# A change to a kernel

A Trainium2 kernel in raw Bass. Each change is traced through the code before it is run; then its result is given, and at the end why.

## The inputs

The reference program's inputs, by name, type and shape:

~~~text
x: float32 [1, 128, 256]
ctx_1024: float32 [1, 12544, 256]
mask_SxS2_ik0: int32 [128, 12544]
mask_BxSxS2_ff0: float32 [1, 128, 12544]
L0_xattn_W: float32 [256, 512]
L0_xattn_b: float32 [256]
L0_attn_ln_g: float32 [256]
L0_attn_ln_b: float32 [256]
L0_attn_W_qkv: float32 [256, 768]
L0_attn_b_qkv: float32 [768]
L0_attn_W_gate: float32 [256, 256]
L0_attn_b_gate: float32 [256]
L0_attn_W_proj: float32 [256, 256]
L0_attn_b_proj: float32 [256]
L0_ffn_Wg: float32 [8, 256]
L0_ffn_W1: float32 [8, 704, 256]
L0_ffn_W2: float32 [8, 704, 256]
L0_ffn_W3: float32 [8, 256, 704]
L1_xattn_w_sim: float32 [768]
L1_xattn_b_sim: float32 [1]
L1_xattn_W_qv: float32 [1024, 256]
L1_xattn_b_qv: float32 [256]
L1_attn_Wk: float32 [256, 256]
L1_attn_Wq: float32 [256, 256]
L1_attn_Wv: float32 [256, 256]
L1_attn_Wu: float32 [256, 256]
L1_attn_kln_w: float32 [16]
L1_attn_kln_b: float32 [16]
L1_attn_qln_w: float32 [16]
L1_attn_qln_b: float32 [16]
L1_ffn_ln_gamma: float32 [256]
L1_ffn_ln_beta: float32 [256]
L1_ffn_fc1_q: int32 [256, 1024]
L1_ffn_fc1_scales: float32 [2, 1024]
L1_ffn_fc1_bias: float32 [1024]
L1_ffn_fc2_q: int32 [1024, 256]
L1_ffn_fc2_scales: float32 [8, 256]
L1_ffn_fc2_bias: float32 [256]
L2_xattn_Wq: float32 [256, 256]
L2_xattn_bq: float32 [256]
L2_xattn_Wk: float32 [256, 256]
L2_xattn_bk: float32 [256]
L2_xattn_Wv: float32 [256, 256]
L2_xattn_bv: float32 [256]
L2_xattn_Wo: float32 [256, 256]
L2_xattn_bo: float32 [256]
L2_attn_Wq: float32 [256, 256]
L2_attn_Wk: float32 [256, 256]
L2_attn_Wv: float32 [256, 256]
L2_attn_Wo: float32 [256, 256]
L2_ffn_gate_w: float32 [8, 256]
L2_ffn_expert_bias: float32 [8]
L2_ffn_w_up: float32 [8, 1024, 256]
L2_ffn_w_down: float32 [8, 256, 1024]
L3_xattn_Wq: float32 [256, 256]
L3_xattn_Wk: float32 [256, 256]
L3_xattn_Wv: float32 [256, 256]
L3_xattn_Wo: float32 [256, 256]
L3_attn_q: float32 [256]
L3_attn_k: float32 [256]
L3_attn_log_decay: float32 [16]
L3_attn_norm_weight: float32 [256]
L3_attn_o_w: float32 [256, 256]
L3_ffn_gate_w: float32 [8, 256]
L3_ffn_wi_gate: float32 [8, 1024, 256]
L3_ffn_wi_up: float32 [8, 1024, 256]
L3_ffn_wo: float32 [8, 256, 1024]
~~~

## The kernel

This version passes the check below. Parts that the changes do not touch are left out, as marked.

~~~python
from contextlib import ExitStack
import numpy as np
import concourse.bass as bass
import concourse.mybir as mybir
F32 = mybir.dt.float32
F32R = mybir.dt.float32r
I32 = mybir.dt.int32
ALU = mybir.AluOpType
ACT = mybir.ActivationFunctionType
X = mybir.AxisListType.X
P = 128
D = 256
# ... lines 13 to 20 left out
CH = 2 * HC
# ... lines 22 to 31 left out
LAYERS = ["L0x", "L0a", "L0f", "L1x", "L1a", "L1f", "L2x", "L2a", "L2f", "L3x", "L3a", "L3f"]
FF = {"L0f": 704, "L2f": 1024, "L3f": 1024}
GATED = ("L0f", "L3f")
# ... lines 35 to 38 left out
PACKS = {
# ... lines 40 to 43 left out
    "L1a": dict(qkv=1536, proj=512, ln_w=512, ln_b=512),
    "L1f": dict(ln_g=256, ln_b=256, b1=1024, b2=256),
    "L2x": dict(wq=512, wk=512, wv=512, proj=512, bq=256, bk=2, bv=256, b_out=256),
    "L2a": dict(qkv=1536, proj=512),
    "L2f": dict(gate=16, bias=8),
    "L3x": dict(wq=512, wk=512, wv=512, proj=512),
    "L3a": dict(proj=512, q=256, k=256, log_decay=16, norm=256),
    "L3f": dict(gate=16),
# ... lines 52 to 56 left out
def stage_lists(layers):
# ... lines 58 to 61 left out
    for layer in layers:
        add(layer, **(NORM if layer != "L3a" else {"dve": ["var", "xn"], "pool": ["rstd"]}))
# ... lines 64 to 74 left out
        elif layer == "L1a":
# ... lines 76 to 80 left out
        elif layer == "L3a":
            add(layer, pe=["num_ps"], dve=["V", "var2"], pool=["rstd2"])
            add(layer, **TAIL)
        elif layer == "L1x":
            add(layer, dve=["A", "AT", "fold", "m", "max", "gmax", "bat", "total", "f", "fT"],
                pe=["AT_ps", "fold_ps", "m_ps", "hc_ps", "total_ps", "fT_ps", "out"], pool=["gmax"], act=["bat"])
        elif layer == "L1f":
            add(layer, **NORM2)
            add(layer, pe=["z_ps0", "z_ps1", "yT_ps0", "yT_ps1", "out"], dve=["z0", "z1", "yT0"],
                act=["y0", "y1", "yT1"])
        elif layer in ("L2x", "L3x"):
            add(layer, pe=["q_ps", "qT_ps"], dve=["q", "q4"])
            if layer == "L3x":
                add(layer, dve=["abs", "onep", "ln", "decays"], act=["e", "ln1p", "decay"])
            add(layer, **TAIL)
        elif layer == "L0f":
            add(layer, pe=["logit"], dve=["weights"])
        elif layer == "L2f":
            add(layer, pe=["logit"], dve=["logit", "weights", "var3"], act=["prob"], pool=["rstd3"])
        elif layer == "L3f":
            add(layer, pe=["logit", "pos", "tokens", "back"], dve=["logit", "onehot", "slots", "tokens", "weighted"],
                act=["prob", "tokens", "back"])
        add(layer, dve=["end"])
    return lists
TB = CH // P
PAIRS = NC * NP
KEY_UNITS = CH // (HC // 2)
VALUE_UNITS = TB // 2
TURNS = 2 * TB // 4
HR = P // 2
# ... lines 111 to 117 stand in the diff
RING = 3
def quad_turned(m):
    return m // 2 - 1 if m >= 2 and m % 2 == 0 else None
def emptied_by(u):
    return "act" if u[0] == "V" or u[0] == "T" and u[2] not in (0, 4) else "dve"
class Plan:
    def __init__(self, layer):
        self.steps = VALUE_STEPS[layer]
        self.kept = KEPT[layer]
        self.values = range(self.kept[0] + DIRECT[layer], VALUE_UNITS)
        units = [("K", 0, 0, nb) for nb in range(KEY_UNITS)] + [("V", 0, b) for b in self.values]
        units += [("K", 0, 1, nb) for nb in range(KEY_UNITS)]
        for m in range(PAIRS):
            units += [("T", m, g) for g in range(3)] + [self.values_of(m)] + [("T", m, g) for g in range(3, TURNS)]
            if quad_turned(m) is not None:
                units.append(("O", quad_turned(m)))
            units.append(self.keys_of(m))
        units.append(("O", PAIRS // 2 - 1))
        self.units = [u for u in units if u]
        self.at = {u: i for i, u in enumerate(self.units)}
        self.counts = {e: [0] for e in ("act", "dve")}
        for u in self.units:
            for e in self.counts:
                self.counts[e].append(self.counts[e][-1] + (emptied_by(u) == e))
    def values_of(self, m):
        c, j = divmod(m, NP)
        if c + 1 in (EARLY, NC) or j not in self.steps or self.steps[j] < self.kept[c + 1]:
            return None
        return ("V", c + 1, self.steps[j])
# ... lines 147 to 151 left out
HELD = [(c, b) for c in range(NC) for b in range(KEPT["L2x"][c])]
# ... lines 153 to 163 left out
def build(nc, a, layers=LAYERS):
    ctx = ExitStack()
    with ctx:
# ... lines 167 to 170 left out
        S4 = ctx.enter_context(nc.psum_tensor("S4", [P, 4, BANK], F32))
        T2 = ctx.enter_context(nc.psum_tensor("T2", [P, 2, BANK], F32))
        O2 = ctx.enter_context(nc.psum_tensor("O2", [P, 2, BANK], F32))
# ... lines 174 to 182 left out
        packs1_used = max(sum(PACKS[n].values()) for n in ("L2a", "L3x", "L3f"))
# ... lines 184 to 201 left out
        vv = arena[:, KD * CH:KD * CH + 2 * TB * D].rearrange("p (b t d) -> p b t d", b=2, t=TB)
# ... lines 203 to 237 left out
        def expert_up(b):
            m = 2 * KD * FF["L3f"]
            return [wide[:, 0:m], wide[:, 6144:6144 + m], arena[:, 4480:4480 + m],
                    sc[:, :, :].rearrange("p a n -> p (a n)")[:, 0:m]][b]
        def expert_down(b):
            m = 2 * KD * FF["L3f"]
# ... lines 244 to 252 left out
        def pk(layer, name, k=None):
# ... lines 254 to 273 left out
        rank, both = take(8), take(16)
# ... lines 275 to 298 left out
        L = {}
        def sems(layer, *names):
            L[layer] = {n: sem(f"{layer}_{n}") for n in names}
        for layer in layers:
# ... lines 303 to 309 left out
            elif layer in ("L2x", "L3x"):
                sems(layer, "ctx_in0", "ctx_in1", "mask_in", "mask_taken", "up_taken", "keys_in00", "keys_in01",
                     "keys_in10", "keys_in11", "s_ready", "s_taken", "p_ready", "t_ready", "t_dve", "t_act", "pv_done", "o_taken",
                     "delta", "alpha", "acc_taken", "finished", "early_in", "early_ready", "early_taken", "direct_ready", "direct_taken",
                     "held_in")
            elif layer == "L1f":
                sems(layer, "q_in")
            elif layer == "L3f":
# ... lines 318 to 340 left out
        def _(sp):
# ... lines 342 to 356 left out
            else:
                load_early_weights("L2x", L["L0x"]["wv_in"])
# ... lines 359 to 371 left out
            def load_expert(e):
                s = L["L3f"]
# ... lines 374 to 382 left out
            def load_early(of):
# ... lines 384 to 386 left out
                if of == "L3x":
                    sp.wait_ge(L["L2x"]["s_taken"], 4 * PAIRS)
                    load_early_weights(of, s["early_in"])
            for i, layer in enumerate(layers):
                prev = layers[i - 1] if i else None
                if layer == "L0x":
# ... lines 393 to 395 left out
                    for c in range(NC):
                        for half, part in enumerate(("first", "second")):
# ... lines 398 to 406 left out
                elif layer == "L1x":
# ... lines 408 to 440 left out
                    load_early("L2x")
                elif layer in ("L2x", "L3x"):
                    s = L[layer]
                    plan = PLANS[layer]
                    def load_mask(c):
                        dst = mask_in.bitcast(I32) if layer == "L2x" else mask_in
                        sp.dma_start(dst, a[f"mask_{layer}"][c]).then_inc(s["mask_in"], 16)
                    sp.wait_ge(s["early_ready"], VALUE_UNITS)
# ... lines 449 to 453 left out
                    def load_held(c):
                        n, units = HELD.index((c, 0)), plan.kept[c]
# ... lines 456 to 460 left out
                        sp.dma_start(vv[:, c % 2, 0:2 * units, :].rearrange("p (u t) d -> p u (t d)", t=2),
                                     held_out[:, n:n + units]).then_inc(s["held_in"], 16)
                    if plan.kept[0]:
# ... lines 464 to 479 left out
                    for c in range(NC):
                        if c:
                            sp.wait_ge(s["mask_taken"], c)
                            load_mask(c)
                            if plan.kept[c]:
# ... lines 485 to 491 left out
                    if layer == "L2x":
                        sp.wait_ge(s["t_ready"], plan.at["K", NC - 1, 1, KEY_UNITS - 1] + 1)
                        load_early("L3x")
                    else:
                        need(sp, "pe", f"{layer}.q_ps")
                        sp.dma_start(packs[1][:, 0:sum(PACKS["L3f"].values())], a["pack_L3f"]).then_inc(pack_in[1], 16)
# ... lines 498 to 504 left out
                elif layer == "L1f" and i == 0:
                    load_quantised(layer)
                elif layer == "L3f":
# ... lines 508 to 534 left out
                if i + 1 < len(layers) and layers[i + 1] != "L3f" and (layers[i + 1] in FF or layers[i + 1] == "L1f"):
# ... lines 536 to 542 left out
                if i + 2 < len(layers) and layers[i + 1] not in ("L1x", "L2x", "L3x") and layers[i + 2] != "L3f":
                    load_pack(layers[i + 2])
            need(sp, "dve", f"{layers[-1]}.end")
            sp.dma_start(a["out"], x[:, :]).then_inc(stored, 16)
            sp.wait_ge(stored, 16)
        @block.gpsimd
        def _(pool):
            def power(layer, stage, of, t, out):
                need(pool, "dve", f"{layer}.{of}")
                done("pool", nc.gpsimd.tensor_tensor(out, t, minus_half[:, 0:t.shape[1]], ALU.pow), f"{layer}.{stage}")
            nc.gpsimd.memset(minus_half[:, :], -0.5).then_inc(filled, 1)
            pool.wait_ge(filled, 1)
            for layer in layers:
                power(layer, "rstd", "var", mv[:, 1:2], rstd)
                if layer in ("L0a", "L1f"):
                    power(layer, "rstd2", "var2", mv[:, 1:2], rstd)
                elif layer == "L3a":
                    power(layer, "rstd2", "var2", mv[:, 1:2], rstd)
                elif layer == "L2f":
                    power(layer, "rstd3", "var3", mv[:, 1:2], rstd)
                elif layer == "L1x":
                    need(pool, "dve", f"{layer}.max")
                    done("pool", nc.gpsimd.partition_all_reduce(gmax, row_max, P, bass.bass_isa.ReduceOp.max),
                         f"{layer}.gmax")
        @block.tensor
        def _(pe):
            mm = nc.tensor.matmul
            def transposes(out, src, n, w=P):
                for t in range(n):
                    last = nc.tensor.transpose(out[0:w, t * P:(t + 1) * P], src[:, t * w:(t + 1) * w], ident)
                return last
            def product(out, lhsT, rhs, n=KD):
# ... lines 575 to 582 stand in the diff
                if b == 0:
                    pe.wait_ge(s["early_in"], 48 if of == "L3x" else 32)
                if free:
                    pe.wait_ge(s["early_taken"], free)
                for t in (2 * b, 2 * b + 1):
                    half, at = divmod(t, TB // 2)
                    for k in range(KD):
                        last = mm(bank[:, (t % 2) * D:(t % 2 + 1) * D], ctx_in[:, half, k, at * P:(at + 1) * P],
                                  early_wv[:, k, :], start=(k == 0), stop=(k == KD - 1))
                last.then_inc(s["early_ready"], 1)
            def after(n, bank, free=0):
                s = L["L0x"]
                if n == 0:
                    pe.wait_ge(s["held_taken"], len(PASSING))
                if free:
                    pe.wait_ge(s["after_taken"], free)
                c, b = AFTER[n]
                chunk = ctx_in if c == NC - 1 else sc[:, 0:2, :].rearrange("p h (k n) -> p h k n", k=KD)
                for t in (2 * b, 2 * b + 1):
                    part, at = divmod(t, TB // 2)
                    for k in range(KD):
                        last = mm(bank[:, (t % 2) * D:(t % 2 + 1) * D], chunk[:, part, k, at * P:(at + 1) * P],
                                  early_wv[:, k, :], start=(k == 0), stop=(k == KD - 1))
                last.then_inc(s["after_ready"], 1)
            def late(n, bank):
                s = L["L0x"]
                c, b = LATE[n]
                halves = L["L1x"]
                if c == 0:
                    pe.wait_ge(halves["ctx_in0"], 16)
                    if 2 * b + 1 >= TB // 2:
                        pe.wait_ge(halves["ctx_in1"], 16)
                for t in (2 * b, 2 * b + 1):
                    part, at = divmod(t, TB // 2)
                    for k in range(KD):
                        last = mm(bank[:, (t % 2) * D:(t % 2 + 1) * D], ctx_in[:, part, k, at * P:(at + 1) * P],
                                  early_wv[:, k, :], start=(k == 0), stop=(k == KD - 1))
                last.then_inc(s["late_ready"], 1)
            def direct(layer, i, bank):
                s = L[layer]
                b = KEPT[layer][0] + i
                for half in range(KD):
                    pe.wait_ge(s[f"ctx_in{half}"], 16)
                for t in (2 * b, 2 * b + 1):
                    part, at = divmod(t, TB // 2)
                    for k in range(KD):
                        last = mm(bank[:, (t % 2) * D:(t % 2 + 1) * D], ctx_in[:, part, k, at * P:(at + 1) * P],
                                  early_wv[:, k, :], start=(k == 0), stop=(k == KD - 1))
                last.then_inc(s["direct_ready"], 1)
            def norm(layer):
                if layer == "L3a":
                    return
                if layer == "L0a":
                    after(0, S4[:, 2])
                    warm(T2[:, 0], 3)
                elif layer == "L2a":
                    early("L3x", 1, O2[:, 1])
                    warm(T2[:, 0], 3)
# ... lines 641 to 654 stand in the diff
                elif layer != layers[0]:
                    warm(T2[:, 0], 11)
                need(pe, "dve", f"{layer}.xn")
                done("pe", transposes(T2[:, 0], xn, KD), f"{layer}.xnT")
            def norm2(layer):
                if layer == "L0a":
# ... lines 661 to 669 stand in the diff
                done("pe", transposes(T2[:, 1], x2, KD), f"{layer}.x2T_ps")
            def tail(layer, wait):
                if layer == "L2x":
# ... lines 673 to 678 stand in the diff
                    warm(S4[:, 0], wait)
                if layer == "L2a":
                    pe.wait_ge(L["L3x"]["early_taken"], 5)
                need(pe, "dve", f"{layer}.o")
                done("pe", transposes(T2[:, 1], x2, KD), f"{layer}.oT_ps")
                need(pe, "dve", f"{layer}.oT")
                if layer == "L2a":
                    pe.wait_ge(L["L3x"]["early_taken"], 6)
                done("pe", product(O2[:, 0, 0:D], oT, pk(layer, "proj", KD)), f"{layer}.out")
            def qkv(layer, src, wait):
                w = pk(layer, "qkv", KD)
                if layer == "L2a":
                    pe.wait_ge(L["L3x"]["early_taken"], 1)
                elif layer == "L0a":
                    pe.wait_ge(L["L0x"]["after_taken"], 3)
                product(S4[:, 0], src, w[:, :, 0:2 * D])
                done("pe", product(S4[:, 1, 0:D], src, w[:, :, 2 * D:3 * D]), f"{layer}.qkv_ps")
                if layer == "L0a":
                    after(3, T2[:, 1])
# ... lines 698 to 704 stand in the diff
                warm(S4[:, 2], wait)
                need(pe, "dve", f"{layer}.qk")
                done("pe", transposes(T2[:, 0], work, 2 * KD), f"{layer}.qkT_ps")
            def heads_products(layer, stage):
                for b in range(4):
                    done("pe", mm(S4[:, b], halfT[:, b // 2, :], blk[:, 4 * b:4 * b + 4, :], start=True, stop=True),
                         f"{layer}.{stage}{b}")
            def cross(layer):
                s = L[layer]
                plan = PLANS[layer]
                wq, wk, wv = (pk(layer, n, KD) for n in ("wq", "wk", "wv"))
                def bank_free(u):
                    if plan.at[u] >= RING:
                        v = plan.units[plan.at[u] - RING]
                        pe.wait_ge(s[f"t_{emptied_by(v)}"], plan.emptied(v))
                def key_unit(c, hf, nb):
                    u = ("K", c, hf, nb)
                    pe.wait_ge(s[f"ctx_in{nb // 2}"], 16 * (c + 1))
                    bank_free(u)
                    for k in range(KD):
                        last = mm(ring(plan, u)[:, 0:HC // 2], wk[:, k, hf * P:(hf + 1) * P],
                                  ctx_in[:, nb // 2, k, (nb % 2) * (HC // 2):(nb % 2 + 1) * (HC // 2)],
                                  start=(k == 0), stop=(k == KD - 1))
                    last.then_inc(s["t_ready"], 1)
                def value_unit(c, b):
                    u = ("V", c, b)
                    pe.wait_ge(s[f"ctx_in{(2 * b + 1) // (TB // 2)}"], 16 * (c + 1))
                    bank_free(u)
                    for t in (2 * b, 2 * b + 1):
# ... lines 734 to 738 left out
                def scores(m, half):
                    c, j = divmod(m, NP)
                    if j % (NP // 2) == 0:
                        pe.wait_ge(s[f"keys_in{j // (NP // 2)}{half}"], KEY_COPIES * 16 * (c + 1))
                    if m or half:
                        pe.wait_ge(s["s_taken"], 4 * m + 2 * half)
                    for n0, n1 in ((0, BANK), (BANK, HC)):
                        for i in range(2):
                            own = slice(HR * i, HR * (i + 1))
                            last = mm(S4f[:, i * 2 * BANK + n0:i * 2 * BANK + n1], q4[own, j, :],
                                      keys4[own, j, half * HC + n0:half * HC + n1], start=True, stop=True)
                    last.then_inc(s["s_ready"], 1)
                def turn(m, g):
                    u = ("T", m, g)
                    if g == 0:
                        pe.wait_ge(s["p_ready"], 2 * m + 1)
                    if 4 * g < TB <= 4 * g + 3:
                        pe.wait_ge(s["p_ready"], 2 * m + 2)
                    bank_free(u)
                    for t in range(4):
                        i, b = divmod(4 * g + t, TB)
                        last = nc.tensor.transpose(ring(plan, u)[:, t * P:(t + 1) * P],
                                                   weights_of(2 * m + i)[:, b * P:(b + 1) * P], ident)
                    last.then_inc(s["t_ready"], 1)
                def multiply(m):
                    c, j = divmod(m, NP)
                    if j == 0:
                        if c == EARLY:
                            pe.wait_ge(s["early_taken"], VALUE_UNITS)
# ... lines 768 to 774 stand in the diff
                    pe.wait_ge(s["t_dve"], plan.emptied(("T", m, 4)))
                    pe.wait_ge(s["t_act"], plan.emptied(("T", m, TURNS - 1)))
                    for t in range(2 * TB):
                        i, b = divmod(t, TB)
                        g = t % 4
                        at = (2 * (m % 2) + i) * P
                        last = mm(O2[32 * g:32 * g + 32, 1, at:at + P], vv[:, c % 2, b, j * 32:(j + 1) * 32],
                                  pT2[:, t * P:(t + 1) * P], start=(b < 4), stop=(b >= TB - 4))
                    last.then_inc(s["pv_done"], 1)
                def turn_quad(quad):
                    u = ("O", quad)
                    pe.wait_ge(s["o_taken"], quad + 1)
                    bank_free(u)
                    transposes(ring(plan, u), o_sb, 4).then_inc(s["t_ready"], 1)
                need(pe, "dve", f"{layer}.xT")
                for nb in range(KEY_UNITS):
                    key_unit(0, 0, nb)
                done("pe", product(O2[:, 1, 0:D], xT, wq), f"{layer}.q_ps")
                need(pe, "dve", f"{layer}.q")
                for half in range(2):
                    last = transposes(S4[:, half], work[:, BANK * (half + 1):BANK * (half + 2)], 4)
                done("pe", last, f"{layer}.qT_ps")
                for b in plan.values:
                    value_unit(0, b)
                need(pe, "dve", f"{layer}.q4")
                for half in range(2):
                    scores(0, half)
                    for nb in (2 * half, 2 * half + 1):
                        key_unit(0, 1, nb)
                for m in range(PAIRS):
# ... lines 805 to 823 left out
            def dispatched(layer):
                s = L[layer]
                F = FF[layer]
                warm(S4[:, 0], 14)
# ... lines 828 to 830 left out
                warm(S4[:, 0], 10)
# ... lines 832 to 906 left out
                    pe.wait_ge(L["L0x"]["after_taken"], len(AFTER))
                up(0)
                for e in range(1, E):
                    up(e)
                    down(e - 1)
                down(E - 1)
            def dense(layer):
                s = L[layer]
                m = KD * FF[layer]
                def up(e):
                    b = e % 2
                    w = expert_cols(layer, e, 0).rearrange("p (k n) -> p k n", k=KD)
                    pe.wait_ge(s[f"up_in{e % HELD_BUFFERS[layer]}"], 16 * (e // HELD_BUFFERS[layer] + 1))
                    for t in range(E):
                        out = S4[:, 2 * b + t // 4, t % 4 * P:(t % 4 + 1) * P]
                        last = product(out, w[:, :, t * P:(t + 1) * P], xT)
                    last.then_inc(s["g_ready"], 1)
                def down(e):
                    b = e % 2
                    w = expert_cols(layer, e, 1).rearrange("p (t n) -> p t n", n=D)
                    pe.wait_ge(s[f"down_in{e % HELD_BUFFERS[layer]}"], 16 * (e // HELD_BUFFERS[layer] + 1))
                    pe.wait_ge(s["t_act"], e + 1)
                    if e >= 2:
                        pe.wait_ge(s["y_taken"], e - 1)
                    product(O2[:, b, 0:D], hidden(b), w, E).then_inc(s["y_ready"], 1)
                up(0)
                for e in range(1, E):
                    up(e)
                    down(e - 1)
# ... lines 936 to 941 stand in the diff
                    need(pe, "dve", f"{layer}.xT")
                    for k in range(KD):
                        mm(O2[:, 0, 0:D], xT[:, k, :], pk(layer, "w1", KD)[:, k, :], start=(k == 0), stop=False)
                    s = L[layer]
                    bufs = [ctx_in[:, :, :, :].rearrange("p h k n -> p (h k n)"),
                            sc[:, 0:2, :].rearrange("p a n -> p (a n)"), arena[:, 0:KD * CH]]
                    pe.wait_ge(s["wv_in"], 16)
                    for u, (c, b) in enumerate(PASSING):
                        first = bufs[c % 3].rearrange("p (h k n) -> p h k n", h=2, k=KD)[:, 0]
                        pe.wait_ge(s[f"first_in{c % 3}"], 16 * (c // 3 + 1))
                        if u >= 4:
                            pe.wait_ge(s["held_taken"], u - 3)
                        for t in (2 * b, 2 * b + 1):
                            for k in range(KD):
                                last = mm(S4[:, u % 4, (t % 2) * D:(t % 2 + 1) * D], first[:, k, t * P:(t + 1) * P],
                                          early_wv[:, k, :], start=(k == 0), stop=(k == KD - 1))
                        last.then_inc(s["held_ready"], 1)
                    warm(T2[:, 1], 3)
                    need(pe, "dve", f"{layer}.mean")
                    for k in range(KD):
                        last = mm(O2[:, 0, 0:D], x2T[:, k, :], pk(layer, "w2", KD)[:, k, :], start=False,
                                  stop=(k == KD - 1))
                    done("pe", last, f"{layer}.out")
                elif layer == "L0a":
                    norm2(layer)
                    need(pe, "dve", f"{layer}.xT")
                    done("pe", product(O2[:, 0, 0:D], xT, pk(layer, "gate", KD)), f"{layer}.gate_ps")
                    need(pe, "dve", f"{layer}.x2T")
                    qkv(layer, x2T, 1)
                elif layer in ("L1a", "L2a"):
                    need(pe, "dve", f"{layer}.xT")
                    qkv(layer, xT, 2)
                if layer in ("L0a", "L2a"):
                    if layer == "L2a":
                        early("L3x", 3, O2[:, 1], 2)
                        early("L3x", 4, T2[:, 1], 3)
                    else:
                        after(6, T2[:, 1], 4)
                        warm(O2[:, 0], 8)
                        pe.wait_ge(L["L0x"]["after_taken"], 6)
                    need(pe, "dve", f"{layer}.qblk")
                    heads_products(layer, "A")
                    if layer == "L2a":
                        pe.wait_ge(L["L3x"]["early_taken"], 4)
                    else:
                        pe.wait_ge(L["L0x"]["after_taken"], 7)
                    for b in range(4):
                        need(pe, "dve", f"{layer}.AT{b}")
                        for h in range(4 * b, 4 * b + 4):
                            last = mm(O2[:, 1, h * (DH + 1):(h + 1) * (DH + 1)], mats3[:, h, :], vaug[:, h, :],
                                      start=True, stop=True)
# ... lines 993 to 1003 stand in the diff
                        if b:
                            need(pe, "act", f"{layer}.pT{b - 1}")
                            for h in range(4 * b - 4, 4 * b):
                                last = mm(O2[:, 1, h * DH:(h + 1) * DH], matsT3[:, h, :], vaug[:, h, 0:DH],
                                          start=True, stop=True)
                    need(pe, "act", f"{layer}.pT3")
                    for h in range(12, H):
                        last = mm(O2[:, 1, h * DH:(h + 1) * DH], matsT3[:, h, :], vaug[:, h, 0:DH],
                                  start=True, stop=True)
                    done("pe", last, f"{layer}.num_ps")
                    tail(layer, 0)
                elif layer == "L3a":
                    warm(S4[:, 0], 13)
                    need(pe, "dve", f"{layer}.V")
                    for h in range(H):
                        last = mm(O2[:, 1, h * DH:(h + 1) * DH], decays[:, h, :], vaug[:, h, 0:DH],
                                  start=True, stop=True)
                    done("pe", last, f"{layer}.num_ps")
                    tail(layer, 13)
                elif layer == "L1f":
                    norm2(layer)
                    need(pe, "dve", f"{layer}.x2T")
                    need(pe, "dve", "L1a.w")
                    w1 = fb[:, 0, 0:2048].rearrange("p (k n) -> p k n", k=KD)
                    w2 = fb[:, 1, 0:2048].rearrange("p (t n) -> p t n", t=8)
                    for i in range(2):
                        done("pe", product(S4[:, i], x2T, w1[:, :, i * BANK:(i + 1) * BANK]), f"{layer}.z_ps{i}")
                    pe.wait_ge(L["L2x"]["early_taken"], VALUE_UNITS)
                    for i in range(2):
                        warm(T2[:, 0], 8 * i)
# ... lines 1034 to 1040 left out
                elif layer in ("L2x", "L3x"):
                    cross(layer)
                elif layer in FF:
                    need(pe, "dve", f"{layer}.xT")
                    if layer == "L2f":
                        pe.wait_ge(L["L3x"]["early_taken"], VALUE_UNITS)
                    done("pe", product(O2[:, 0, 0:E], xT, pk(layer, "gate", KD)), f"{layer}.logit")
                    (dispatched if layer == "L3f" else dense if layer == "L2f" else gated_dense)(layer)
                elif layer == "L1x":
# ... lines 1050 to 1097 left out
                    warm(T2[:, 0], 3)
                    need(pe, "dve", f"{layer}.f")
                    warm(T2[:, 0], 6)
# ... lines 1101 to 1103 left out
                    warm(T2[:, 0], 3)
# ... lines 1105 to 1112 left out
        def _(act):
            def cross(layer):
                s = L[layer]
                plan = PLANS[layer]
                bias = pk(layer, "bk") if layer == "L2x" else None
                def key_unit(c, hf, nb):
# ... lines 1119 to 1126 left out
                    if bias is None:
                        ins = nc.scalar.activation(dst, src, ACT.Copy)
# ... lines 1129 to 1131 left out
                def value_unit(c, b):
# ... lines 1133 to 1136 left out
                    nc.scalar.activation(vv[:, c % 2, 2 * b:2 * b + 2, :].rearrange("p t n -> p (t n)"), ring(plan, u),
                                         ACT.Copy).then_inc(s["t_act"], 1)
                def take_turned(m, g):
# ... lines 1140 to 1143 left out
                    nc.scalar.activation(pT2[:, g * BANK:(g + 1) * BANK], ring(plan, u), ACT.Copy).then_inc(s["t_act"], 1)
                def take_quad(quad):
# ... lines 1146 to 1148 left out
                    nc.scalar.activation(o_sb[:, :], O2[:, 1, :], ACT.Copy).then_inc(s["o_taken"], 1)
# ... lines 1150 to 1177 left out
                for m in range(PAIRS):
# ... lines 1179 to 1195 left out
                    if layer == "L3x" and m >= PAIRS - NP:
                        decay(m % NP)
                take_quad(PAIRS // 2 - 1)
            def dispatched(layer):
                s = L[layer]
                need(act, "pe", f"{layer}.tokens")
                done("act", nc.scalar.activation(tokensT[:, 1], T2[:, 1], ACT.Copy), f"{layer}.tokens")
                for p in range(E // 2):
                    act.wait_ge(s["g_ready"], 2 * p + 1)
                    nc.scalar.activation(gated.rearrange("p (i n) -> p i n", i=2), S4[:, 0:2], ACT.Silu) \
                        .then_inc(s["act_done"], 1)
                    if p == 0:
                        need(act, "pe", f"{layer}.back")
                        done("act", nc.scalar.activation(backT, T2[:, 0], ACT.Copy), f"{layer}.back")
                    act.wait_ge(s["t_ready"], 2 * p + 2)
                    nc.scalar.activation(hidT[:, 4:8, :].rearrange("p t n -> p (t n)"), T2[:, 1], ACT.Copy) \
                        .then_inc(s["t_act"], 1)
            def gated_dense(layer):
                s = L[layer]
                for e in range(E):
                    act.wait_ge(s["g_ready"], 2 * e + 1)
                    if e:
                        act.wait_ge(s["h_ready"], e)
                    nc.scalar.activation(gated[:, 0:5 * P], S4f[:, 0:5 * P], ACT.Silu)
                    nc.scalar.activation(gated[0:HR, 5 * P:6 * P], S4f[0:HR, 5 * P:6 * P], ACT.Silu)
                    nc.scalar.activation(gated[0:HR, 6 * P:7 * P], S4f[HR:P, 5 * P:6 * P], ACT.Copy) \
                        .then_inc(s["act_done"], 1)
            def dense(layer):
                s = L[layer]
                for e in range(E):
                    b = e % 2
                    act.wait_ge(s["g_ready"], e + 1)
                    if e >= 2:
# ... lines 1229 to 1234 stand in the diff
                nc.scalar.activation(vv[:, EARLY % 2, 2 * b:2 * b + 2, :].rearrange("p t n -> p (t n)"), bank,
                                     ACT.Copy).then_inc(s["early_taken"], 1)
            def take_after(n, bank):
                act.wait_ge(L["L0x"]["after_ready"], n + 1)
                nc.scalar.activation(held(AFTER[n]), bank, ACT.Copy).then_inc(L["L0x"]["after_taken"], 1)
            for layer in layers:
                if layer == "L0x":
                    s = L[layer]
                    bufs = [ctx_in[:, :, :, :].rearrange("p h k n -> p (h k n)"),
                            sc[:, 0:2, :].rearrange("p a n -> p (a n)"), arena[:, 0:KD * CH]]
                    for c in range(NC):
                        act.wait_ge(s[f"second_in{c % 3}"], 16 * (c // 3 + 1))
                        half = bufs[c % 3].rearrange("p (h k n) -> p h k n", h=2, k=KD)[:, 1]
                        for k in range(KD):
                            nc.scalar.activation(half[:, k], half[:, k], ACT.Copy,
                                                 accum_out=parts4[:, c, 1, k:k + 1]).then_inc(s["second_summed"], 1)
                elif layer == "L0a":
                    take_after(0, S4[:, 2])
                    take_after(1, S4[:, 3])
                    take_after(2, S4[:, 1])
                    need(act, "dve", f"{layer}.g")
                    done("act", nc.scalar.activation(x2[:, :], x2[:, :], ACT.Sigmoid, accum_out=row), f"{layer}.sig")
                    take_after(3, T2[:, 1])
                    take_after(4, O2[:, 1])
                    take_after(5, S4[:, 3])
                    take_after(6, T2[:, 1])
                    take_after(7, S4[:, 1])
                elif layer == "L2a":
                    take_early("L3x", 0, S4[:, 0])
                    take_early("L3x", 1, O2[:, 1])
                    need(act, "dve", f"{layer}.neg")
                    done("act", nc.scalar.activation(work[:, 512:1024], work[:, 512:1024], ACT.Exp), f"{layer}.elu")
                    take_early("L3x", 2, T2[:, 1])
                    take_early("L3x", 3, O2[:, 1])
# ... lines 1269 to 1279 stand in the diff
                        done("act", nc.scalar.activation(piece, piece, ACT.Exp), f"{layer}.p{b}")
                    def take_turned(b):
                        need(act, "pe", f"{layer}.turned{b}")
                        done("act", nc.scalar.activation(matsT[:, b * BANK:(b + 1) * BANK], S4[:, b], ACT.Copy),
                             f"{layer}.pT{b}")
                    soft(0)
                    for b in range(1, 4):
# ... lines 1287 to 1295 stand in the diff
                        done("act", nc.scalar.activation(half_hid, half_hid, ACT.Silu), f"{layer}.y{i}")
                    need(act, "pe", f"{layer}.yT_ps1")
# ... lines 1298 to 1308 stand in the diff
                        take_early("L3x", 6, T2[:, 1])
                    if layer != "L0f":
                        need(act, "dve", f"{layer}.logit")
                        done("act", nc.scalar.activation(prob, prob, ACT.Exp, accum_out=row), f"{layer}.prob")
                    (dispatched if layer == "L3f" else dense if layer == "L2f" else gated_dense)(layer)
                elif layer == "L1x":
                    s = L[layer]
                    def take_late(n, bank):
                        act.wait_ge(L["L0x"]["late_ready"], n + 1)
                        if n == 0:
                            act.wait_ge(L["L0x"]["held_out"], 16 * len(FIRST_OUT))
                        elif n == 2:
                            act.wait_ge(L["L0x"]["after_out"], 16 * len(AFTER[5:]))
                        nc.scalar.activation(held(LATE[n]), bank, ACT.Copy).then_inc(L["L0x"]["late_taken"], 1)
                    take_late(0, S4[:, 2])
                    take_late(1, S4[:, 3])
                    for n in range(2 * NC):
                        if n == HELD_AT // HC:
                            act.wait_ge(L["L0x"]["held_out"], 16 * len(FIRST_OUT))
                        act.wait_ge(s["s_ready"], n + 1)
                        if n == 2 * NC - 1:
                            act.wait_ge(s["s_taken"], 2 * NC)
                        nc.scalar.activation(arena[:, n * HC:(n + 1) * HC], S4f[:, n % 2 * 2 * BANK:n % 2 * 2 * BANK + HC],
                                             ACT.Copy).then_inc(s["moved"], 1)
                    take_late(2, O2[:, 0])
                    for n in range(2 * NC):
                        if n == 1:
                            take_late(3, O2[:, 1])
                        at = n * HC
                        for i, (n0, n1) in enumerate(((0, 4 * P), (4 * P, HC)) if n == 0 else ((0, HC),)):
# ... lines 1339 to 1346 left out
        def _(dve):
# ... lines 1348 to 1363 left out
            def norm(layer):
# ... lines 1365 to 1367 left out
                if layer == "L3a":
# ... lines 1369 to 1384 left out
            def tail(layer):
                need(dve, "pe", f"{layer}.oT_ps")
                done("dve", V.tensor_copy(oT.rearrange("p k n -> p (k n)"), T2[:, 1, 0:D]), f"{layer}.oT")
                if layer == "L1a":
# ... lines 1389 to 1408 left out
                link(V.tensor_tensor(eye_a, eye_a, C["before"], ALU.mult))
# ... lines 1410 to 1482 left out
            def cross(layer):
# ... lines 1484 to 1486 left out
                def key_unit(c, hf, nb):
# ... lines 1488 to 1491 left out
                    if layer == "L2x":
# ... lines 1493 to 1512 left out
                def take_mask(c):
                    dve.wait_ge(s["mask_in"], 16 * c + 16)
                    if layer == "L2x":
# ... lines 1516 to 1546 left out
                def decay(j):
                    ld = pk("L3a", "log_decay")
                    if j == 0:
                        packed(dve, "L3a")
# ... lines 1551 to 1553 left out
                        link(V.tensor_tensor(x2[:, :], pk("L3a", "q"), pk("L3a", "k"), ALU.mult))
# ... lines 1555 to 1570 left out
                if layer == "L2x":
# ... lines 1572 to 1591 left out
                for m in range(PAIRS):
# ... lines 1593 to 1614 left out
                    if layer == "L3x" and c == NC - 1:
# ... lines 1616 to 1622 left out
                if layer == "L2x":
# ... lines 1624 to 1629 left out
            for layer in layers:
# ... lines 1631 to 1633 left out
                if layer == "L0x":
# ... lines 1635 to 1637 left out
                    def take_held(c):
                        for u, of in enumerate(PASSING):
# ... lines 1640 to 1702 left out
                elif layer == "L1a":
# ... lines 1704 to 1740 left out
                    dve.wait_ge(L["L1f"]["q_in"], 64)
# ... lines 1742 to 1746 left out
                elif layer == "L3a":
# ... lines 1748 to 1758 left out
                elif layer == "L1f":
# ... lines 1760 to 1772 left out
                elif layer in ("L2x", "L3x"):
# ... lines 1774 to 1907 left out
def layout(i):
# ... lines 1909 to 1946 left out
    ups = {"L0f": ["L0_ffn_W1", "L0_ffn_W2"], "L2f": ["L2_ffn_w_up"], "L3f": ["L3_ffn_wi_gate", "L3_ffn_wi_up"]}
    downs = {"L0f": "L0_ffn_W3", "L2f": "L2_ffn_w_down", "L3f": "L3_ffn_wo"}
    for layer, names in ups.items():
# ... lines 1950 to 1971 left out
~~~

## The check

Each version is built for the chip and then run in the instruction-level simulator with its race detector on. The run must end, and the outputs must be finite and agree with the reference within bounds. A version can fail by a data race, a semaphore race, a deadlock, NaN or inf, wrong values, a read of memory that it has not written, or a refusal by the build. The simulator fills memory that was never written with NaN and refuses most reads of bytes that still belong to an earlier tile.

## Change 1, to the kernel above

~~~diff
--- before.py
+++ after.py
@@ -111,7 +111,8 @@
 KEY_COPIES = 4
 EARLY = 1
 KEPT = {"L2x": [4, 0, 2, 2, 7, 2, 7], "L3x": [0] * 7}
-DIRECT = {"L2x": 1, "L3x": 3}
+DIRECT = {"L2x": 3, "L3x": 3}
+AHEAD = {"L2x": 2, "L3x": 0}
 LATE = [(0, 2), (0, 3), (6, 5), (6, 6)]
 KEY_STEPS = [(hf, nb) for hf in range(KD) for nb in range(KEY_UNITS)]
 VALUE_STEPS = {"L2x": {0: 2, 2: 3, 3: 4, 4: 5, 6: 6}, "L3x": {j: j for j in range(VALUE_UNITS)}}
@@ -575,8 +576,9 @@
                 for k in range(n):
                     last = mm(out, lhsT[:, k, :], rhs[:, k, :], start=(k == 0), stop=(k == n - 1))
                 return last
+            sparse = [True]
             def warm(bank, n):
-                for _ in range(n // 2):
+                for _ in range(n // 2 if sparse[0] else n):
                     mm(bank[:, 0:P], ident, ident, start=True, stop=True)
             def early(of, b, bank, free=0):
                 s = L[of]
@@ -641,14 +643,14 @@
                 elif layer == "L2f":
                     early("L3x", 6, T2[:, 1])
                     warm(T2[:, 0], 3)
-                elif layer == "L1f":
-                    early("L2x", 4, T2[:, 1])
-                    warm(T2[:, 0], 3)
+                elif layer == "L1a":
+                    early("L2x", 0, T2[:, 1])
+                    warm(T2[:, 0], 4)
                 elif layer == "L1x":
                     late(0, S4[:, 2])
                     warm(T2[:, 0], 7)
                 elif layer in DIRECT:
-                    for n in range(DIRECT[layer]):
+                    for n in range(AHEAD[layer], DIRECT[layer]):
                         direct(layer, n, S4[:, n])
                     warm(T2[:, 0], 0 if layer == "L3x" else 7)
                     pe.wait_ge(L[layer]["direct_taken"], DIRECT[layer])
@@ -661,9 +663,9 @@
                     after(1, S4[:, 3])
                     after(2, S4[:, 1])
                 elif layer == "L1f":
-                    early("L2x", 5, O2[:, 1])
-                    early("L2x", 6, S4[:, 3])
-                    pe.wait_ge(L["L2x"]["early_taken"], 5)
+                    pe.wait_ge(L["L2x"]["early_taken"], VALUE_UNITS)
+                    direct("L2x", 0, O2[:, 1])
+                    direct("L2x", 1, S4[:, 3])
                 else:
                     warm(T2[:, 1], 13)
                 need(pe, "dve", f"{layer}.x2")
@@ -673,6 +675,8 @@
                     early("L3x", 0, S4[:, 0])
                 elif layer == "L2a":
                     early("L3x", 5, O2[:, 0])
+                elif layer == "L1a":
+                    early("L2x", 6, S4[:, 0])
                 elif layer == "L0a":
                     after(7, S4[:, 1])
                 else:
@@ -698,7 +702,7 @@
                     after(4, O2[:, 1])
                     after(5, S4[:, 3], 2)
                 if layer == "L1a":
-                    for b, bank in enumerate((T2[:, 1], O2[:, 0], O2[:, 1], T2[:, 1])):
+                    for b, bank in enumerate((O2[:, 0], O2[:, 1], T2[:, 1], O2[:, 0]), 1):
                         early("L2x", b, bank, max(b - 2, 0))
                 elif layer == "L2a":
                     early("L3x", 2, T2[:, 1])
@@ -768,7 +772,7 @@
                         else:
                             if plan.kept[c]:
                                 pe.wait_ge(s["held_in"], 16 * sum(1 for k in plan.kept[0:c + 1] if k))
-                            if plan.kept[c] < VALUE_UNITS:
+                            if plan.kept[c] + (0 if c else DIRECT[layer]) < VALUE_UNITS:
                                 pe.wait_ge(s["t_act"], plan.emptied(("V", c, VALUE_UNITS - 1)))
                     if m % 2 == 0 and m:
                         pe.wait_ge(s["o_taken"], m // 2)
@@ -936,6 +940,7 @@
                 down(E - 1)
             pe.wait_ge(consts_in, 16)
             for layer in layers:
+                sparse[0] = layer not in ("L3x", "L3a", "L3f")
                 norm(layer)
                 packed(pe, layer)
                 if layer == "L0x":
@@ -993,11 +998,12 @@
                     done("pe", last, f"{layer}.num_ps")
                     tail(layer, 5)
                 elif layer == "L1a":
-                    pe.wait_ge(L["L2x"]["early_taken"], 4)
-                    warm(O2[:, 1], 11)
+                    early("L2x", 5, O2[:, 1], 3)
+                    warm(T2[:, 1], 6)
                     need(pe, "dve", f"{layer}.kblk")
                     heads_products(layer, "S")
                     warm(T2[:, 1], 4)
+                    pe.wait_ge(L["L2x"]["early_taken"], 6)
                     for b in range(4):
                         need(pe, "act", f"{layer}.p{b}")
                         done("pe", transposes(S4[:, b], mats[:, b * BANK:(b + 1) * BANK], 4), f"{layer}.turned{b}")
@@ -1229,6 +1235,11 @@
                         act.wait_ge(s["y_ready"], e - 1)
                     nc.scalar.activation(arena[:, b * 1024:(b + 1) * 1024].rearrange("p (i n) -> p i n", i=2),
                                          S4[:, 2 * b:2 * b + 2], ACT.Gelu).then_inc(s["t_act"], 1)
+            def take_direct(layer, n, bank):
+                b = KEPT[layer][0] + n
+                act.wait_ge(L[layer]["direct_ready"], n + 1)
+                nc.scalar.activation(vv[:, 0, 2 * b:2 * b + 2, :].rearrange("p t n -> p (t n)"), bank,
+                                     ACT.Copy).then_inc(L[layer]["direct_taken"], 1)
             def take_early(of, b, bank):
                 s = L[of]
                 act.wait_ge(s["early_ready"], b + 1)
@@ -1269,11 +1280,12 @@
                     take_early("L3x", 4, T2[:, 1])
                     take_early("L3x", 5, O2[:, 0])
                 elif layer == "L1a":
-                    for b, bank in enumerate((T2[:, 1], O2[:, 0], O2[:, 1])):
-                        take_early("L2x", b, bank)
+                    take_early("L2x", 0, T2[:, 1])
+                    take_early("L2x", 1, O2[:, 0])
                     need(act, "dve", f"{layer}.var2")
                     done("act", nc.scalar.activation(head_b, head_a, ACT.Sqrt), f"{layer}.std2")
-                    take_early("L2x", 3, T2[:, 1])
+                    for b, bank in enumerate((O2[:, 1], T2[:, 1], O2[:, 0], O2[:, 1]), 2):
+                        take_early("L2x", b, bank)
                     def soft(b):
                         need(act, "dve", f"{layer}.sm{b}")
                         piece = mats[:, b * BANK:(b + 1) * BANK]
@@ -1287,9 +1299,10 @@
                         soft(b)
                         take_turned(b - 1)
                     take_turned(3)
+                    take_early("L2x", 6, S4[:, 0])
                 elif layer == "L1f":
-                    for b, bank in ((4, T2[:, 1]), (5, O2[:, 1]), (6, S4[:, 3])):
-                        take_early("L2x", b, bank)
+                    take_direct("L2x", 0, O2[:, 1])
+                    take_direct("L2x", 1, S4[:, 3])
                     for i in range(2):
                         half_hid = hid[:, i * BANK:(i + 1) * BANK]
                         need(act, "dve", f"{layer}.z{i}")
@@ -1298,11 +1311,8 @@
                     done("act", nc.scalar.activation(hidT[:, 4:8, :].rearrange("p t n -> p (t n)"), S4[:, 3], ACT.Copy),
                          f"{layer}.yT1")
                 elif layer in ("L2x", "L3x"):
-                    for n in range(DIRECT[layer]):
-                        b = KEPT[layer][0] + n
-                        act.wait_ge(L[layer]["direct_ready"], n + 1)
-                        nc.scalar.activation(vv[:, 0, 2 * b:2 * b + 2, :].rearrange("p t n -> p (t n)"), S4[:, n],
-                                             ACT.Copy).then_inc(L[layer]["direct_taken"], 1)
+                    for n in range(AHEAD[layer], DIRECT[layer]):
+                        take_direct(layer, n, S4[:, n])
                     cross(layer)
                 elif layer in FF:
                     if layer == "L2f":
~~~

### Trace

1. The hunks, in diff order.
- `DIRECT["L2x"]` goes from 1 to 3. `AHEAD = {"L2x": 2, "L3x": 0}` is new.
- `warm` halves its count only while `sparse[0]` is true.
- PE `norm`: the L1f branch (early 4) goes. An L1a branch does `early 0` into T2[:,1] and `warm(T2[:,0], 4)`. The direct loop starts at `AHEAD`.
- PE `norm2` L1f: early 5 and 6 are replaced by a wait for early_taken 7 and directs 0 and 1 into O2[:,1] and S4[:,3].
- PE `tail` L1a: `early 6` into S4[:,0].
- PE `qkv` L1a: units 1 to 4 go to O2[:,0], O2[:,1], T2[:,1], O2[:,0].
- `multiply`: the chunk 0 wait now counts `DIRECT`.
- Layer loop: `sparse[0]` is set per layer.
- PE L1a body: the wait for 4 and `warm(O2[:,1], 11)` become `early 5` into O2[:,1] with free 3, then `warm(T2[:,1], 6)`. A wait for 6 comes later.
- ACT: `take_direct` is new, the takes of L1a are reordered, L1f takes directs 0 and 1, and the L2x/L3x loop starts at `AHEAD`.

2. Plan counts. Early units 0 to 6 and the wait counts give VALUE_UNITS = 7. For L2x, `range(4 + 3, 7)` is empty, so no ("V", 0, b) exists. Does `multiply` still look up ("V", 0, 6)? The new condition is 4 + 3 < 7, false for L2x, so the lookup is skipped. For L3x it is 0 + 3 < 7, so the lookup stays and the unit exists. PE has already waited for `direct_taken` 3 in the L2x `norm`. This closes.

3. L1a `norm`. `early("L2x", 0, T2[:, 1])` waits for early_in 32 because b == 0. SP calls `load_early("L2x")` in its L1x section, before L1a. The L1x readers of T2[:,1] lie in lines left out, so that reuse is not settled here. The warm goes to T2[:,0], another bank.

4. `qkv` of L1a, with `max(b - 2, 0)`:
- b = 1: O2[:,0], free 0, after PE has needed `L1a.xT`.
- b = 2: O2[:,1], free 0.
- b = 3: T2[:,1], free 1. ACT has taken unit 0, the previous holder.
- b = 4: O2[:,0], free 2. Unit 1 is taken.
ACT's bank list matches: 0 T2[:,1], 1 O2[:,0], 2 O2[:,1], 3 T2[:,1], 4 O2[:,0], 5 O2[:,1]. Each overwrite up to here has its taken count.

5. L1a body. `early("L2x", 5, O2[:, 1], 3)` waits for early_taken 3, so units 0, 1 and 2 are out. Unit 2 was the holder of O2[:,1], so this write is ordered.
The next line is `warm(T2[:, 1], 6)`. In L1a `sparse[0]` is True, so 6 // 2 = 3 matmuls write T2[:,1][0:128]. T2[:,1] holds unit 3, whose removal is the fourth increment of early_taken. Has PE waited for 4?

6. The PE waits between `early 3` and that warm are: early_taken 2 (for unit 4), `need(pe, "dve", "L1a.qk")`, and early_taken 3. `pe.wait_ge(L["L2x"]["early_taken"], 6)` stands only after `heads_products` and the second `warm(T2[:, 1], 4)`. The removed line was `pe.wait_ge(..., 4)`, the count that covered unit 3.
Could `qk` imply the take of unit 3? On ACT, the order is take 0, take 1, `std2`, then takes 2 and 3. A DVE stage that waits for `std2` proves only what ACT did before it. DVE's own lines for L1a are left out, but the printed ACT signal DVE can use before `qk` is `std2`, which precedes take 3.

7. Timing at that point: when early_taken reaches 3, ACT begins its 512-column read of T2[:,1] for unit 3. PE, whose last wait asks only for that count, runs the four matmuls of `early 5` and then writes T2[:,1]. Nothing orders the two. The Trainium skill's PSUM page says two engines on one bank and quadrant at once collide without arbitration. If the warm lands first, the first 128 columns of unit 3 become identity values. The second warm on T2[:,1] comes after `need kblk`, and no printed ACT step after take 3 feeds it, so it shares the fault.

8. The rest of L1a. The wait for 6 stands before the `turned` transposes, so O2[:,1] is free of unit 5 before `num_ps`. `early 6` into S4[:,0] follows PE's need of `act pT3`, and ACT read S4[:,0] as `turned0` earlier. Its take follows `take_turned(3)`. These close.

9. L1f. `early_taken` 7 comes before the directs. O2[:,1] last held `num_ps`, which DVE read before `o`. S4[:,3] last held `turned3`, which ACT read before `pT3`. `direct` waits for `ctx_in0` and `ctx_in1`, which SP loads for L2x after early_ready 7; SP's exact lines 449 to 453 are left out, so an extra wait there cannot be excluded. Units 4 and 5 go to vv[:,0] tiles 8 to 11, clear of the held tiles 0 to 7. ACT's y0 and y1 follow `take_direct` on its queue, so the later use of S4[:,3] for `yT` is covered by PE's need of those stages.

10. Direct 2 in L2x uses S4[:,2] on both sides, with direct_ready 3 and direct_taken 3. The counts agree, and `early_wv` is not reloaded for L3x until L2x's own waits have passed.

11. Ranking. The unordered pair is PE's `warm(T2[:, 1], 6)` against ACT's take of early unit 3. It exists on every schedule and is met in L1a, before the L1f uncertainty. A race detector should report it before any output is compared; wrong values could be the consequence otherwise. The forecast is a data race.

Verdict before the run: it fails with a data race (chance of passing: 6 in 100).

### Result

The version failed with a data race.

~~~text
PsumBankConflict: PSUM bank conflict (core 0): PE WRITE(T2) and the earlier Activation READ(T2) both use PSUM bank 5, partitions 0-31, and nothing orders them: the earlier instruction is Activation instruction #86 and engine PE is only synchronized with Activation instructions through #85.
Prior Instruction I-12542 : ACT Activation wait:S[L2x_early_ready]>=4 out=[dt.float32@arena_set+8704:[[12544, 128], [1, 512]]] in=[dt.float32@T2_set+512:[[1024, 128], [1, 512]], 0, 1, 0] func=ActivationFunctionType.Copy  update:S[L2x_early_taken]++1
Current Instruction I-1704 :  PE Matmult out=[dt.float32@T2_set+512:[[1024, 128], [1, 128]]] in=[dt.float32@consts_set:[[650, 128], [1, 128]], dt.float32@consts_set:[[650, 128], [1, 128]]] start_tensor_calc=True stop_tensor_calc=True tile_size=(128, 128) tile_position=(0, 0) 
~~~

## Trying a fix

Steps 5 to 7 found it: PE instruction I-1704 is `warm(T2[:, 1], 6)`, and Activation #86 (I-12542, early_ready 4) is the take of unit 3. PE's wait for 3 covers only #85. PE must wait for 4 before both warms; the wait for 6 comes too late.

~~~diff
--- before.py
+++ after.py
@@ -1000,4 +1000,5 @@
                 elif layer == "L1a":
                     early("L2x", 5, O2[:, 1], 3)
+                    pe.wait_ge(L["L2x"]["early_taken"], 4)
                     warm(T2[:, 1], 6)
                     need(pe, "dve", f"{layer}.kblk")
~~~

The fourth `early_taken` increment completes the read of T2[:,1], so both warms follow it. Unit 3 was issued in `qkv` and its take follows `std2` and take 2, already covered by the wait for 3, so no cycle arises. Units 5 and 6 keep their new places. The remaining risk lies behind this fault: the earlier writes to `vv`, and SP's left-out waits before the L1f directs. A pass is more likely than not. Chance of passing: 76 in 100.

The patched version passed the check.

The pass confirms that the added wait for 4 closes the conflict in the simulator; the patched version was not run on a chip. It cures the fault: PE orders both warms behind the take of unit 3. It gives up the overlap of the first warm with that take, while the products of unit 5 may still overlap it. The other early units and the directs keep the change's places. No run tested the second warm alone.

## Why change 1 failed

The rule that decides the case is that two engines' accesses to one PSUM bank and quadrant have to be ordered, by bank and not by address; it comes from the Trainium skill's PSUM page. Before the change, the removed wait for 4 stood ahead of the first filler, which went to O2[:,1], and so ahead of `warm(T2[:, 1], 4)` too. On trn2 colliding reads mostly return wrong data, so a chip run can give wrong values.

The trace in hindsight. The forecast of a data race was right. Steps 5 to 7 decided it, and they hold.

Step 6 rests in part on left-out DVE lines for `qk`; the message settles that, since PE is synchronized with Activation only through #85. Step 3 left the L1x reuse of T2[:,1] open, and step 9 left SP's lines 449 to 453 open; the patched version shares both, so its pass settles them for the simulator. Step 7's remark on the second warm is not shown by the message, but the wait for 4 covers that warm as well.

To carry over. When a rotation of PSUM banks is changed and an old wait is removed, check that each filler write to a bank, such as `warm`, is ordered after the take of the unit that last filled that bank, by its taken count or by another wait that covers it. The count passed for the neighbouring product need not cover it.
